# A change to a kernel

A Trainium2 kernel in raw Bass. Each change is traced through the code before it is run; then its result is given, and at the end why.

## The inputs

From the reference program:

~~~python
kernel_name = 'mk_sandwich_d1_jaxref_r4_c83c6a'
~~~

The reference program's inputs, by name, type and shape:

~~~text
L0_attn_x: float32 [1, 4096, 512]
L0_attn_A_log: float32 [512, 16]
L0_attn_D_skip: float32 [512]
L0_attn_W_x: float32 [512, 96]
L0_attn_W_dt: float32 [64, 512]
L0_attn_b_dt: float32 [512]
L0_ffn_gate_w: float32 [512, 8]
L0_ffn_w1: float32 [8, 512, 2048]
L0_ffn_b1: float32 [8, 2048]
L0_ffn_w2: float32 [8, 2048, 512]
L0_ffn_b2: float32 [8, 512]
L0_ffn_wd: float32 [8, 512, 32]
L0_ffn_wu: float32 [8, 32, 512]
L0_ffn_sw1: float32 [512, 2048]
L0_ffn_sb1: float32 [2048]
L0_ffn_sw2: float32 [2048, 512]
L0_ffn_sb2: float32 [512]
L0_ffn_swd: float32 [512, 32]
L0_ffn_swu: float32 [32, 512]
~~~

## The kernel

This version passes the check below. Parts that the changes do not touch are left out, as marked.

~~~python
from contextlib import ExitStack
import concourse.bass as bass
from concourse import mybir
F32 = mybir.dt.float32
F32R = mybir.dt.float32r
I32 = mybir.dt.int32
ALU = mybir.AluOpType
ACT = mybir.ActivationFunctionType
AXX = mybir.AxisListType.X
P = 128
T, D = 4096, 512
NS, RANK = 16, 64
DT = D // P
CH = 512
CT = CH // P
NCH = T // CH
NT = T // P
E, K = 8, 2
# ... lines 19 to 23 left out
def after(eng, sem, value):
    if isinstance(value, int) and value <= 0:
        return
    eng.wait_ge(sem, value)
def pass_gate(eng, sem, value, gate):
    after(eng, sem, value)
    eng.sem_inc(gate, 1)
def in_pairs(eng, body, first, last, peel=1):
# ... lines 32 to 34 left out
    with eng.Fori(first + peel, last) as i:
# ... lines 36 to 41 left out
def staged(eng, *stages):
# ... lines 43 to 47 left out
    in_pairs(eng, body, 0, NCH // 2, 2)
    for c in range(NCH, NCH + max(lag for lag, _ in stages)):
        for lag, f in stages:
            if c - lag < NCH:
                f((c - lag) // 2, (c - lag) % 2)
def prepare(nc, sem, const, x, A_log, D_skip, W_x, W_dt, b_dt, dt_d, dtx_d, bc_d, sk_d):
    ident, A_neg, eps = const["ident"], const["A_neg"], const["eps"]
    NX = RANK + 2 * NS
    with ExitStack() as ctx:
        def sb(name, shape, dt=F32):
            return ctx.enter_context(nc.sbuf_tensor(name, shape, dt))
# ... lines 59 to 63 left out
        alog = sb("alog", [P, DT, NS])
        dsk = sb("dsk", [P, DT])
        xin, xn, xnT = two("xin", [P, CT, D]), two("xn", [P, CT, D]), two("xnT", [P, DT, CH])
        st, mv = two("st", [P, CT, 6]), two("mv", [P, CT, 2])
        sd, rstd, nmr = two("sd", [P, CT]), two("rstd", [P, CT]), two("nmr", [P, CT])
        xpT = two("xpT", [NX, CH])
        au = two("au", [P, DT, CH])
        w1 = two("w1", [P, DT, CH])
        lg = two("lg", [P, DT, CH])
        rz = two("rz", [P, DT, CH])
        dx = two("dx", [P, DT, CH])
        sk = two("sk", [P, DT, CH])
        psT = [ctx.enter_context(nc.psum_tensor(f"a_psT{q}", [P, CH], F32)) for q in range(2)]
        psX = ctx.enter_context(nc.psum_tensor("a_psX", [P, CH], F32))
        psZ = ctx.enter_context(nc.psum_tensor("a_psZ", [P, DT, CH], F32))
# ... lines 79 to 82 left out
        s_st, s_mv, s_sd, s_rs, s_nm = (sem(f"a_{n}") for n in ("stats", "meanvar", "std", "rstd", "nmr"))
        s_xn, s_xT, s_xnT, s_xp, s_xpT, s_z = (
            sem(f"a_{n}") for n in ("normed", "transposed", "xnT", "xp", "xpT", "z"))
        s_rz, s_az, s_u, s_w1, s_lg, s_d, s_a, s_n, s_dt, s_dx, s_sk = (
            sem(f"a_{n}") for n in ("z_out", "absz", "u", "w1", "ln", "w1_less_1", "relu_ln", "rest", "dt", "dtx", "skip"))
        g_sp, g_pool, g_dve = (sem(f"a_gate_{n}") for n in ("sp", "pool", "dve"))
        s_out = [sem(f"a_stored{q}") for q in range(2)]
        STORES = 5 * 16
        block = ctx.enter_context(nc.Block("prepare"))
        @block.sync
        def _(sp):
            def load(i, q):
                c = i * 2 + q
                pass_gate(sp, s_xn, (c - 1) * CT, g_sp)
                sp.dma_start(xin[q][:, :, :], x[bass.ds(c * CH, CH), :].rearrange("(t p) d -> p t d", p=P))\
                    .then_inc(s_xin[q], 16)
            def store(i, q):
                c = i * 2 + q
                cols = bass.ds(c * CH, CH)
                pass_gate(sp, s_xpT, c + 1, g_sp)
                sp.dma_start(bc_d[:, cols], xpT[q][RANK:NX, :]).then_inc(s_out[q], 16)
                pass_gate(sp, s_sk, (c + 1) * DT, g_sp)
                sp.dma_start(sk_d[:, :, cols].rearrange("a p t -> p a t"), sk[q][:, :, :]).then_inc(s_out[q], 16)
                pass_gate(sp, s_dt, c + 1, g_sp)
                sp.dma_start(dt_d[:, :, cols].rearrange("a p t -> p a t"), lg[q][:, :, :]).then_inc(s_out[q], 16)
                pass_gate(sp, s_dx, c + 1, g_sp)
                for h in range(2):
                    sp.dma_start(dtx_d[2 * h:2 * h + 2, :, cols].rearrange("a p t -> p a t"),
                                 dx[q][:, 2 * h:2 * h + 2, :]).then_inc(s_out[q], 16)
            staged(sp, (0, load), (3, store))
            for q in range(2):
                sp.wait_ge(s_out[q], STORES * NCH // 2)
        @block.gpsimd
        def _(pool):
# ... lines 117 to 122 left out
            def skip(i, q):
# ... lines 124 to 126 left out
                for d in range(DT):
                    nc.gpsimd.tensor_scalar(sk[q][:, d, :], xnT[q][:, d, :], dsk[:, d:d + 1], None, ALU.mult)\
# ... lines 129 to 138 left out
        def _(act):
            with nc.allow_non_contiguous_dma(reason="512 biases and skips"):
                act.dma_start(bdt[:, :], b_dt.rearrange("(t p) -> p t", p=P)).then_inc(s_w, 16)
                act.dma_start(dsk[:, :], D_skip.rearrange("(t p) -> p t", p=P)).then_inc(s_w, 16)
            act.dma_start(wx[:, :, :], W_x.rearrange("(t p) n -> p t n", p=P)).then_inc(s_w, 16)
            act.dma_start(wdt[:, :], W_dt).then_inc(s_w, 16)
            act.dma_start(alog[:, :, :], A_log.rearrange("(t p) n -> p t n", p=P)).then_inc(s_alog, 16)
# ... lines 146 to 149 left out
            def norm(i, q):
                c = i * 2 + q
                act.wait_ge(s_mv, (c + 1) * CT)
                nc.scalar.activation(sd[q][:, :], mv[q][:, :, 1], ACT.Sqrt, bias=eps[:, :]).then_inc(s_sd, 1)
                act.wait_ge(s_nm, c + 1)
                after(act, s_xT, (c - 1) * DT)
                for t in range(CT):
                    nc.scalar.activation(xn[q][:, t, :], xin[q][:, t, :], ACT.Identity, bias=nmr[q][:, t:t + 1],
                                         scale=rstd[q][:, t:t + 1]).then_inc(s_xn, 1)
            def project(i, q):
# ... lines 160 to 163 left out
                nc.scalar.copy(xpT[q][:, :], psX[0:NX, :]).then_inc(s_xpT, 1)
            def decay(i, q):
# ... lines 166 to 170 left out
                nc.scalar.activation(au[q][:, :, :], au[q][:, :, :], ACT.Exp, scale=-1.0).then_inc(s_u, 1)
# ... lines 172 to 177 left out
            staged(act, (2, decay), (0, norm), (1, project), (2, log))
        @block.vector
        def _(dve):
            dve.wait_ge(s_ea, 1)
            nc.vector.tensor_scalar(A_neg[:, :, :], A_neg[:, :, :], -1.0, None, ALU.mult).then_inc(s_A, 1)
            dve.wait_ge(s_w, 64)
            def stats(i, q):
                c = i * 2 + q
                dve.wait_ge(s_xin[q], (i + 1) * 16)
                for t in range(CT):
                    nc.vector.bn_stats(st[q][:, t, :], xin[q][:, t, :]).then_inc(s_st, 1)
                after(dve, s_sd, c - 1)
                for t in range(CT):
                    pass_gate(dve, s_st, c * CT + t + 1, g_dve)
                    nc.vector.bn_aggr(mv[q][:, t, :], st[q][:, t, :]).then_inc(s_mv, 1)
            def scale(i, q):
# ... lines 194 to 196 left out
                nc.vector.reciprocal(rstd[q][:, :], sd[q][:, :]).then_inc(s_rs, 1)
                dve.wait_ge(s_rs, c + 1)
                dve.wait_ge(s_mv, (c + 1) * CT)
                nc.vector.scalar_tensor_tensor(nmr[q][:, :], mv[q][:, :, 0], -1.0, rstd[q][:, :], ALU.mult, ALU.mult)\
                    .then_inc(s_nm, 1)
            def evacuate(i, q):
                c = i * 2 + q
                after(dve, s_xp, c - 1)
                after(dve, s_dx, c - 1)
                after(dve, s_sk, (c - 1) * DT)
                for t in range(DT):
                    dve.wait_ge(s_xT, c * DT + t + 1)
                    nc.vector.tensor_copy(xnT[q][:, t, :], psT[t % 2][:, :]).then_inc(s_xnT, 1)
            def take_z(i, q):
                c = i * 2 + q
                dve.wait_ge(s_z, c + 1)
                after(dve, s_dt, c - 1)
                for t in range(DT):
                    nc.vector.tensor_scalar(rz[q][:, t, :], psZ[:, t, :], bdt[:, t:t + 1], None, ALU.add)\
                        .then_inc(s_rz, 1)
            def one_plus(i, q):
                c = i * 2 + q
                dve.wait_ge(s_u, c + 1)
                after(dve, s_n, c - 1)
                nc.vector.tensor_scalar(w1[q][:, :, :], au[q][:, :, :], 1.0, None, ALU.add).then_inc(s_w1, 1)
            def logs(i, q):
                c = i * 2 + q
                dve.wait_ge(s_lg, c + 1)
                nc.vector.tensor_scalar(w1[q][:, :, :], w1[q][:, :, :], -1.0, None, ALU.add).then_inc(s_d, 1)
                nc.vector.scalar_tensor_tensor(rz[q][:, :, :], rz[q][:, :, :], 0.0, lg[q][:, :, :], ALU.max, ALU.add)\
                    .then_inc(s_a, 1)
            def product(i, q):
                c = i * 2 + q
                dve.wait_ge(s_dt, c + 1)
                nc.vector.tensor_tensor(dx[q][:, :, :], lg[q][:, :, :], xnT[q][:, :, :], ALU.mult).then_inc(s_dx, 1)
            staged(dve, (2, take_z), (0, stats), (3, product), (1, evacuate), (0, scale), (2, one_plus), (2, logs))
        @block.tensor
        def _(pe):
            pe.wait_ge(s_ident, 1)
            pe.wait_ge(s_w, 64)
            def body(i, q):
                c = i * 2 + q
                pe.wait_ge(s_xn, (c + 1) * CT)
                for d in range(DT):
                    after(pe, s_xnT, c * DT + d - 1)
                    for t in range(CT):
                        last = nc.tensor.transpose(psT[d % 2][:, t * P:(t + 1) * P],
                                                   xn[q][:, t, d * P:(d + 1) * P], ident[:, :])
                    last.then_inc(s_xT, 1)
                after(pe, s_xpT, c)
                for d in range(DT):
                    pe.wait_ge(s_xnT, c * DT + d + 1)
                    last = nc.tensor.matmul(psX[0:NX, :], wx[:, d, :], xnT[q][:, d, :],
                                            start=(d == 0), stop=(d == DT - 1))
                last.then_inc(s_xp, 1)
                pe.wait_ge(s_xpT, c + 1)
                after(pe, s_rz, c * DT)
                for d in range(DT):
                    last = nc.tensor.matmul(psZ[:, d, :], wdt[:, d * P:(d + 1) * P], xpT[q][0:RANK, :],
                                            start=True, stop=True)
                last.then_inc(s_z, 1)
# ... lines 258 to 270 stand in the diff
    ident, A_neg, eps, mv1 = const["ident"], const["A_neg"], const["eps"], const["mv_x1"]
    PASSES, UNITS = NCH * DT, NCH * NU
    with ExitStack() as ctx:
        def sb(name, shape, dt=F32):
# ... lines 275 to 284 stand in the diff
        yo = two("yo", [P, CT, D])
        st, mv = sb("b_st", [P, CT, 6]), sb("b_mv", [P, CT, 2])
# ... lines 287 to 300 stand in the diff
        s_out = [sem(f"b_stored{q}") for q in range(2)]
# ... lines 302 to 326 stand in the diff
                after(sp, s_x1, c * CT)
                sp.dma_start(xr[:, :, :], rows(x, c)).then_inc(s_xr, 16)
            def store(c):
# ... lines 330 to 369 stand in the diff
                after(act, s_yn, c * CT)
                nc.scalar.copy(ys[:, :, d * P:(d + 1) * P], psY[:, :, :]).then_inc(s_ys, 1)
            def std(c):
                act.wait_ge(s_mv, (c + 1) * CT)
                nc.scalar.activation(sd[:, :], mv[:, :, 1], ACT.Sqrt, bias=eps[:, :]).then_inc(s_sd, 1)
            def norm(c, t):
                act.wait_ge(s_nm, c + 1)
                after(act, s_out[c % 2], c // 2 * 16)
                nc.scalar.activation(yo[c % 2][:, t, :], ys[:, t, :], ACT.Identity, bias=nmr[:, t:t + 1],
                                     scale=rstd[:, t:t + 1]).then_inc(s_yn, 1)
# ... lines 380 to 401 stand in the diff
                norm(NCH - 1, t)
        @block.vector
# ... lines 404 to 427 stand in the diff
            def aggregate(c):
                after(dve, s_sd, c)
                dve.wait_ge(s_st, (c + 1) * CT)
                for t in range(CT):
                    nc.vector.bn_aggr(mv[:, t, :], st[:, t, :]).then_inc(s_mv, 1)
            def scale(c):
                dve.wait_ge(s_sd, c + 1)
                after(dve, s_yn, c * CT)
                nc.vector.reciprocal(rstd[:, :], sd[:, :]).then_inc(s_rs, 1)
                dve.wait_ge(s_rs, c + 1)
                nc.vector.scalar_tensor_tensor(nmr[:, :], mv[:, :, 0], -1.0, rstd[:, :], ALU.mult, ALU.mult)\
                    .then_inc(s_nm, 1)
            def residual(c, t):
                if t == 0:
                    dve.wait_ge(s_xr, (c + 1) * 16)
                dve.wait_ge(s_yn, c * CT + t + 1)
                nc.vector.tensor_tensor(yo[c % 2][:, t, :], yo[c % 2][:, t, :], xr[:, t, :], ALU.add).then_inc(s_x1, 1)
            def stats_x1(c, t):
                dve.wait_ge(s_x1, c * CT + t + 1)
                nc.vector.bn_stats(st2[:, t, :], yo[c % 2][:, t, :]).then_inc(s_st2, 1)
            def aggregate_x1(c):
# ... lines 449 to 467 stand in the diff
                    if k in (22, 23, 24, 25):
                        stats_x1(c - 1, k - 22)
                    if k == 26:
                        aggregate_x1(c - 1)
            for t in range(CT):
                stats(NCH - 1, t)
            aggregate(NCH - 1)
            scale(NCH - 1)
            for t in range(CT):
                residual(NCH - 1, t)
            for t in range(CT):
                stats_x1(NCH - 1, t)
            aggregate_x1(NCH - 1)
        @block.gpsimd
# ... lines 482 to 514 stand in the diff
                                            skip_group_check=True)
                last.then_inc(s_y, 1)
            def add_skip(s):
                loaded(pe, s)
                for t in range(CT):
                    last = nc.tensor.matmul(psY[:, t, :], sk[s % 2][:, t * P:(t + 1) * P], ident[:, :],
                                            start=False, stop=True, is_transpose=True, skip_group_check=True)
                last.then_inc(s_yc, 1)
            for g in range(UNITS):
                add(g)
                if g % NS == NS - 1:
                    add_skip(g // NS)
J = FC + 1
BT = 4
SB = T // (BT * P)
ST = SLOTS // P
EB = ((0, 2), (2, 4), (6, 4))
PIECES = 4 + 2 * FC
L3 = 3 * LR
RING = 4
FRONT = (2, 6, 10, 14)
HOT = 4
PICKED = 4 + 6 * K
LEAD, TRAIL = 3, 2
def experts(nc, sem, const, w, x1_d, xt_d, sh_d, y_d):
    ident, eps, mv1 = const["ident"], const["eps"], const["mv_x1"]
    wgt, row_g = const["wgt"], const["row_g"]
    with ExitStack() as ctx:
        def sb(name, shape, dt=F32, where=ctx):
            return where.enter_context(nc.sbuf_tensor(name, shape, dt))
        W1h, W1l = sb("W1h", [P, FC, DT, P], F32R), sb("W1l", [P, FC, DT, P], F32R)
        W2h, W2l = sb("W2h", [P, FC, D], F32R), sb("W2l", [P, FC, D], F32R)
        L1h, L1l = sb("L1h", [P, DT, P], F32R), sb("L1l", [P, DT, P], F32R)
        L2 = sb("L2", [L3, D], F32R)
        X = [(sb(f"X{n}h", [P, DT, r], F32R), sb(f"X{n}l", [P, DT, r], F32R)) for n, r in (("a", 512), ("b", 512))]
        h32 = sb("h32", [P, 512])
        hh = [sb(f"hh{q}", [P, 512], F32R) for q in range(2)]
        hl = [sb(f"hl{q}", [P, 512], F32R) for q in range(2)]
        raw = [sb(f"raw{q}", [P, 512]) for q in range(RING)]
        xrow = [sb(f"xrow{q}", [P, D]) for q in range(2)]
        yst = [sb(f"yst{q}", [P, D]) for q in range(2)]
        b2bc = sb("b2bc", [P, D])
        lg = sb("lg", [P, NT, E])
        b1T = sb("b1T", [P, (E + 1) * FC])
        b1e = sb("b1e", [P, FC])
        graw = sb("graw", [P, DT, E])
        rs1, nm1 = sb("rs1", [P, NT]), sb("nm1", [P, NT])
        slot_tok = sb("slot_tok", [P, E * ST])
        idx = sb("idx", [P, ST], I32)
        rt = ExitStack()
        OH = sb("OH", [P, K, NT, E], F32, rt)
        RA = sb("RA", [P, K, NT, E], F32, rt)
        RB = sb("RB", [P, K, NT, E], F32, rt)
        U, ones = sb("U", [P, P], F32, rt), sb("ones", [P, P], F32, rt)
        m8, r8, w8 = sb("m8", [P, NT], F32, rt), sb("r8", [P, NT], F32, rt), sb("w8", [P, E], F32, rt)
        mx, pos = sb("mx", [P, K, NT], F32, rt), sb("pos", [P, K, NT], F32, rt)
        tok, tok_f = sb("tok", [P, NT], I32, rt), sb("tok_f", [P, NT], F32, rt)
        count_i = RA[:, :, :, :].rearrange("p k t e -> p (k t e)").bitcast(I32)[:, 0:P]
        count_f = U
        late = RB[:, 1, :, :].rearrange("p t e -> p (t e)").bitcast(I32)
        row_i = late[:, 0:K * NT].rearrange("p (k t) -> p k t", k=K)
        hl_i = late[:, K * NT:3 * K * NT].rearrange("p (h k t) -> p h k t", h=2, k=K)
# ... lines 577 to 579 left out
        X.append((sb("Xch", [P, DT, 256], F32R), sb("Xcl", [P, DT, 256], F32R)))
        low1 = [xrow[0][:, k * P:(k + 1) * P] for k in range(HOT)]
        high1 = [xrow[1][:, k * P:k * P + E * ST] for k in range(HOT)]
        psH = [ctx.enter_context(nc.psum_tensor(f"c_psH{q}", [P, 512], F32)) for q in range(2)]
        psT = [ctx.enter_context(nc.psum_tensor(f"c_psT{q}", [P, DT, P], F32)) for q in range(2)]
        psY = [ctx.enter_context(nc.psum_tensor(f"c_psY{t}", [P, D], F32)) for t in range(BT)]
# ... lines 586 to 603 left out
        g_sp, g_pool, g_pe, g_act, g_dve = (sem(f"c_gate_{n}") for n in ("sp", "pool", "pe", "act", "dve"))
        block = ctx.enter_context(nc.Block("experts"))
# ... lines 606 to 612 left out
        def piece(wset, w_):
            W1, W2, WD, WU = wset
            r = raw[w_ % RING]
            if w_ < 2:
                a = slice(2 * w_, 2 * w_ + 2)
# ... lines 618 to 621 left out
            if w_ < 4:
                a = slice((w_ - 2) * 256, (w_ - 1) * 256)
# ... lines 624 to 639 left out
        def _(sp):
            def load_chunk(s, wset, j):
                for w_ in pieces_of(j):
                    pass_gate(sp, s_wlo, s * PIECES + w_ - RING + 1, g_sp)
                    src, view = piece(wset, w_)[:2]
                    if w_ in (2, 3):
                        for g in range(2):
                            sp.dma_start(view[g * LR:(g + 1) * LR, :], src).then_inc(s_raw[w_ % RING], 16)
                        view = view[2 * LR:L3, :]
                    sp.dma_start(view, src).then_inc(s_raw[w_ % RING], 16)
# ... lines 650 to 673 left out
            def bias2(e, at):
                pass_gate(sp, s_yev, at["t0"], g_sp)
                sp.dma_start(b2bc[:, :], w["b2"][bass.ds(e, 1), :].rearrange("o d -> (o d)").partition_broadcast(P))\
# ... lines 677 to 679 left out
            sp.dma_start(b2bc[:, :], w["sb2"].partition_broadcast(P)).then_inc(s_b2, 16)
# ... lines 681 to 683 left out
            for j in range(J):
                load_chunk(0, SHARED_W, j)
                if j - 2 in FRONT:
                    row_in(1, FRONT.index(j - 2))
                if j - 4 in FRONT:
                    row_out(1, FRONT.index(j - 4))
# ... lines 690 to 712 left out
        def _(act):
            def convert(s, w_, used=None):
# ... lines 715 to 718 left out
                nc.scalar.copy(hi, view).then_inc(s_whi, 1)
            def convert_chunk(s, j, old=None):
                for w_ in pieces_of(j):
                    convert(s, w_, None if old is None else old["B"] * J + j + 1)
# ... lines 723 to 728 left out
            def x_hi(at, xb, used, t):
# ... lines 730 to 732 left out
                nc.scalar.copy(X[xb][0][:, :, t * P:(t + 1) * P], psT[t % 2][:, :, :]).then_inc(s_xhi, 1)
            def run(at, b1, logits=False, nxt=None, wset=None, lead=False, extra=None):
                G, n = at["B"] * J, at["n"]
                for j in range(J):
                    if lead and j + LEAD < J:
                        convert_chunk(0, j + LEAD)
                    if nxt and nxt[3] and j + 1 in FRONT:
                        nxt[3](FRONT.index(j + 1))
                    act.wait_ge(s_mm1, G + j + 1)
                    after(act, s_hlo, G + j)
                    if j == 0:
                        nc.scalar.activation(h32[0:L3, 0:n * P], psH[0][0:L3, 0:n * P], ACT.Gelu).then_inc(s_gelu, 1)
                        if logits:
                            nc.scalar.copy(h32[L3:L3 + E, :], psH[0][L3:L3 + E, :]).then_inc(s_lT, 1)
# ... lines 747 to 751 left out
                    if nxt and j - 1 in FRONT and FRONT.index(j - 1) < nxt[0]["n"]:
                        x_hi(*nxt[:3], FRONT.index(j - 1))
# ... lines 754 to 763 left out
            nc.scalar.copy(L1h[:, :, L3:L3 + E], graw[:, :, :]).then_inc(s_ghi, 1)
# ... lines 765 to 769 left out
            nc.scalar.copy(b1T[:, 0:E * FC], psH[0][:, 0:E * FC]).then_inc(s_b1, 1)
            act.wait_ge(s_bt, 2)
            nc.scalar.copy(b1T[:, E * FC:], psH[1][:, 0:FC]).then_inc(s_b1, 1)
# ... lines 773 to 788 left out
            def expert_blocks(e, last=False):
# ... lines 790 to 792 left out
                nc.scalar.copy(b1e[:, :], b1T[:, bass.ds(e * FC, FC)]).then_inc(s_b1e, 1)
# ... lines 794 to 859 left out
        def _(dve):
            def x_lo(at, xb, t):
                dve.wait_ge(s_xhi, at["t0"] + t + 1)
                cols = slice(t * P, (t + 1) * P)
                nc.vector.tensor_tensor(X[xb][1][:, :, cols], psT[t % 2][:, :, :], X[xb][0][:, :, cols].bitcast(F32),
                                        ALU.subtract).then_inc(s_xlo, 1)
            def run(at, bias_count, logits=False, nxt=None, extra=None):
                G, n = at["B"] * J, at["n"]
                for j in range(J):
                    a = (slice(0, P), slice(0, n * P))
                    after(dve, s_mm2, G + j - 1 if j >= 2 else G)
                    dve.wait_ge(s_gelu, G + j + 1)
                    if j == 0:
                        two, third = ((slice(*r), a[1]) for r in ((0, 2 * LR), (2 * LR, L3)))
                        nc.vector.tensor_copy(hh[0][two], h32[two])
                        nc.vector.tensor_copy(hl[0][third], h32[third]).then_inc(s_hhi, 1)
                        dve.wait_ge(s_hhi, G + 1)
                        nc.vector.tensor_tensor(hh[0][third], h32[third], hl[0][third].bitcast(F32), ALU.subtract)\
                            .then_inc(s_hlo, 1)
                    else:
                        nc.vector.tensor_copy(hh[j % 2][a], h32[a]).then_inc(s_hhi, 1)
                        dve.wait_ge(s_hhi, G + j + 1)
# ... lines 882 to 887 left out
                    if nxt and j - 1 in FRONT and FRONT.index(j - 1) < nxt[0]["n"]:
                        x_lo(*nxt, FRONT.index(j - 1))
# ... lines 890 to 892 left out
                dve.wait_ge(s_mm2, G + J)
# ... lines 894 to 897 left out
            count = [0]
            def step(ins):
                count[0] += 1
                ins.then_inc(s_v, 1)
                dve.wait_ge(s_v, count[0])
# ... lines 903 to 912 left out
            def probabilities():
# ... lines 914 to 916 left out
                step(v.tensor_tensor(lg[:, :, :], lg[:, :, :], over_e(r8[:, :]), ALU.mult))
            def pick(k):
                step(v.tensor_reduce(wgt[:, k, :], lg[:, :, :], AXX, ALU.max))
                step(v.tensor_tensor(RB[:, k, :, :], lg[:, :, :], over_e(wgt[:, k, :]), ALU.is_equal))
                step(v.tensor_tensor(RB[:, k, :, :], RB[:, k, :, :], w8b, ALU.mult))
                step(v.tensor_reduce(mx[:, k, :], RB[:, k, :, :], AXX, ALU.max))
                step(v.tensor_tensor(OH[:, k, :, :], RB[:, k, :, :], over_e(mx[:, k, :]), ALU.is_equal))
                if k + 1 < K:
                    step(v.scalar_tensor_tensor(lg[:, :, :], OH[:, k, :, :], -2.0, lg[:, :, :], ALU.mult, ALU.add))
                else:
                    assert count[0] == PICKED
# ... lines 928 to 933 left out
            def sums(k):
                for e in range(E):
                    step(v.tensor_tensor_scan(RA[:, k, :, e], ones[:, 0:NT], RB[:, k, :, e], 0.0, ALU.mult, ALU.add))
            def places():
# ... lines 938 to 941 left out
                step(v.tensor_tensor(RA[:, :, :, :], RA[:, :, :, :], OH[:, :, :, :], ALU.mult))
                step(v.tensor_reduce(pos[:, :, :].rearrange("p k t -> p (k t)"),
                                     RA[:, :, :, :].rearrange("p k t e -> p (k t) e"), AXX, ALU.add))
            def table_rows():
                keep, row, far = (RB[:, 0, i * 8:(i + 1) * 8, :].rearrange("p (k a) e -> p k (a e)", k=K)
                                  for i in range(3))
                step(v.tensor_scalar(keep, pos[:, :, :], float(CAP), None, ALU.is_lt))
                step(v.tensor_tensor(wgt[:, :, :], wgt[:, :, :], keep, ALU.mult))
                for k in range(K):
                    step(v.tensor_scalar(row[:, k, :], mx[:, k, :], -float(SLOTS), float(E * SLOTS + k * CAP),
                                         ALU.mult, ALU.add))
                step(v.tensor_tensor(row, row, pos[:, :, :], ALU.add))
                step(v.tensor_tensor(far, row, keep, ALU.mult))
                step(v.tensor_copy(row_g[:, :, :], far))
                step(v.tensor_scalar(far, keep, -float(E * SLOTS), float(E * SLOTS), ALU.mult, ALU.add))
# ... lines 957 to 965 left out
            def find_slots():
                dve.wait_ge(s_rows, 1)
                for g in range(K * NT):
# ... lines 969 to 972 left out
                    v.tensor_scalar(high1[g % HOT], count_f[:, 0:E * ST], hl_f[:, 0, k, t:t + 1], tok_f[:, t:t + 1],
                                    ALU.is_equal, ALU.mult).then_inc(s_high, 1)
# ... lines 975 to 981 left out
            nc.vector.scalar_tensor_tensor(nm1[:, :], mv1[:, :, 0], -1.0, rs1[:, :], ALU.mult, ALU.mult)\
# ... lines 983 to 1007 left out
        def _(pe):
# ... lines 1009 to 1025 left out
            def run(at, xb, s, logits=False, nxt=None, extra=None):
                G, n = at["B"] * J, at["n"]
                Xh, Xl = X[xb]
                cols = slice(0, n * P)
                def up(j):
                    pe.wait_ge(s_wlo, s * PIECES + (4 if j == 0 else 4 + 2 * j))
                    after(pe, s_gelu, G + j - 1 if j >= 2 else G)
# ... lines 1033 to 1041 left out
                    products(psH[j % 2][:, cols], [((wh[:, d, :], wl[:, d, :]), (Xh[:, d, cols], Xl[:, d, cols]))
                                                   for d in range(DT)]).then_inc(s_mm1, 1)
                def down(j):
                    if j == 0:
                        after(pe, s_yev, at["t0"])
                    pe.wait_ge(s_hlo, G + j + 1)
                    for t in range(n):
                        c = slice(t * P, (t + 1) * P)
# ... lines 1050 to 1058 left out
                for j in range(J):
# ... lines 1060 to 1067 left out
                    if nxt and j in FRONT and FRONT.index(j) < nxt["n"]:
                        t = FRONT.index(j)
# ... lines 1070 to 1107 left out
def combine(nc, sem, const, x1_d, sh_d, y_d, out):
    wgt, row_g, eps = const["wgt"], const["row_g"], const["eps"]
    N, G = 6, 2
    NG = NT // G
    with ExitStack() as ctx:
        def ring(name, *shape):
            return [ctx.enter_context(nc.sbuf_tensor(f"d_{name}{q}", [P, G, *shape], F32)) for q in range(N)]
        y0, y1, shr, x1r = ring("y0", D), ring("y1", D), ring("sh", D), ring("x1", D)
        st, mv, sd, rs, nm = ring("st", 6), ring("mv", 2), ring("sd"), ring("rs"), ring("nm")
        s_g0, s_g1, s_l, s_o = ([sem(f"d_{n}{q}") for q in range(N)]
                                for n in ("first_gathered", "second_gathered", "loaded", "stored"))
        s_a, s_b, s_c, s_st, s_mv, s_sd, s_rs, s_nm, s_n, s_x = (
            sem(f"d_{n}") for n in ("w0y0", "w1y1", "sum", "stats", "meanvar", "std", "rstd", "nmr", "normed", "x2"))
        block = ctx.enter_context(nc.Block("combine"))
        @block.sync
        def _(sp):
            def rows(a, g):
                return a[g * G * P:(g + 1) * G * P, :].rearrange("(t p) d -> p t d", p=P)
            def store(g):
                sp.wait_ge(s_x, (g + 1) * G)
                sp.dma_start(rows(out, g), y0[g % N][:, :, :]).then_inc(s_o[g % N], 16)
            for g in range(NG):
                q = g % N
                after(sp, s_x, (g - N + 1) * G)
# ... lines 1132 to 1135 left out
            for g in range(NG - N + 2, NG):
                store(g)
            for q in range(N):
                sp.wait_ge(s_o[q], len(range(q, NG, N)) * 16)
        @block.gpsimd
        def _(pool):
            for g in range(NG):
                q = g % N
                after(pool, s_o[q], g // N * 16)
                for k, (dst, s_g) in enumerate(((y0, s_g0), (y1, s_g1))):
                    for t in range(G):
                        nc.gpsimd.indirect_dma_start(
                            out=dst[q][:, t, :], out_offset=None, in_=y_d[:, :],
                            in_offset=bass.IndirectOffsetOnAxis(ap=row_g[:, k, g * G + t:g * G + t + 1], axis=0),
                            bounds_check=E * SLOTS - 1).then_inc(s_g[q], 16)
        @block.scalar
        def _(act):
            def weigh(g):
                q = g % N
                act.wait_ge(s_g0[q], (g // N + 1) * G * 16)
                for t in range(G):
                    nc.scalar.mul(y0[q][:, t, :], y0[q][:, t, :], wgt[:, 0, g * G + t:g * G + t + 1]).then_inc(s_a, 1)
            def norm(g):
                q = g % N
                act.wait_ge(s_mv, (g + 1) * G)
                nc.scalar.activation(sd[q][:, :], mv[q][:, :, 1], ACT.Sqrt, bias=eps[:, :]).then_inc(s_sd, 1)
                act.wait_ge(s_nm, g + 1)
                for t in range(G):
                    nc.scalar.activation(y0[q][:, t, :], y0[q][:, t, :], ACT.Identity, bias=nm[q][:, t:t + 1],
                                         scale=rs[q][:, t:t + 1]).then_inc(s_n, 1)
            for g in range(NG):
                weigh(g)
                if g >= 1:
                    norm(g - 1)
            norm(NG - 1)
        @block.vector
        def _(dve):
            v = nc.vector
            def add(g):
                q = g % N
                dve.wait_ge(s_g1[q], (g // N + 1) * G * 16)
                for t in range(G):
                    dve.wait_ge(s_a, g * G + t + 1)
                    v.scalar_tensor_tensor(y0[q][:, t, :], y1[q][:, t, :], wgt[:, 1, g * G + t:g * G + t + 1],
                                           y0[q][:, t, :], ALU.mult, ALU.add).then_inc(s_b, 1)
                dve.wait_ge(s_l[q], (g // N + 1) * 32)
                for t in range(G):
                    dve.wait_ge(s_b, g * G + t + 1)
                    v.scalar_tensor_tensor(y0[q][:, t, :], shr[q][:, t, :], 0.2, y0[q][:, t, :], ALU.mult, ALU.add)\
                        .then_inc(s_c, 1)
                for t in range(G):
                    dve.wait_ge(s_c, g * G + t + 1)
                    v.bn_stats(st[q][:, t, :], y0[q][:, t, :]).then_inc(s_st, 1)
                for t in range(G):
                    dve.wait_ge(s_st, g * G + t + 1)
                    v.bn_aggr(mv[q][:, t, :], st[q][:, t, :]).then_inc(s_mv, 1)
            def scale(g):
                q = g % N
                dve.wait_ge(s_sd, g + 1)
                v.reciprocal(rs[q][:, :], sd[q][:, :]).then_inc(s_rs, 1)
                dve.wait_ge(s_rs, g + 1)
                v.scalar_tensor_tensor(nm[q][:, :], mv[q][:, :, 0], -1.0, rs[q][:, :], ALU.mult, ALU.mult)\
                    .then_inc(s_nm, 1)
            def residual(g):
                q = g % N
                for t in range(G):
                    dve.wait_ge(s_n, g * G + t + 1)
                    v.tensor_tensor(y0[q][:, t, :], y0[q][:, t, :], x1r[q][:, t, :], ALU.add).then_inc(s_x, 1)
            for g in range(NG):
                add(g)
                if g >= 1:
                    scale(g - 1)
                if g >= 2:
                    residual(g - 2)
            scale(NG - 1)
            residual(NG - 2)
            residual(NG - 1)
_INS = dict(x="L0_attn_x", A_log="L0_attn_A_log", D_skip="L0_attn_D_skip", W_x="L0_attn_W_x", W_dt="L0_attn_W_dt",
            b_dt="L0_attn_b_dt", gate="L0_ffn_gate_w", w1="L0_ffn_w1", b1="L0_ffn_b1", w2="L0_ffn_w2", b2="L0_ffn_b2",
            wd="L0_ffn_wd", wu="L0_ffn_wu", sw1="L0_ffn_sw1", sb1="L0_ffn_sb1", sw2="L0_ffn_sw2", sb2="L0_ffn_sb2",
            swd="L0_ffn_swd", swu="L0_ffn_swu")
def program(nc, a, out):
    with ExitStack() as ctx:
        def sem(name):
            return ctx.enter_context(nc.semaphore(name))
        def dram(name, shape, dt=F32):
            return nc.dram_tensor(name, shape, dt).ap()
        dt_d, dtx_d = dram("dt_d", (DT, P, T)), dram("dtx_d", (DT, P, T))
        bc_d, sk_d = dram("bc_d", (2 * NS, T)), dram("sk_d", (DT, P, T))
        x1_d, xt_d, sh_d = dram("x1_d", (T, D)), dram("xt_d", (T, D)), dram("sh_d", (T, D))
        y_d = dram("y_d", (E * SLOTS, D))
        const = {n: ctx.enter_context(nc.sbuf_tensor(n, s, d)) for n, s, d in (
# ... lines 1228 to 1235 stand in the diff
def kernel(**inputs):
    import numpy as np
    import concourse.bacc as bacc
    from concourse.bass_utils import run_bass_kernel_spmd
    nc = bacc.Bacc("TRN2", target_bir_lowering=False, num_devices=1)
    arrays = {short: np.ascontiguousarray(inputs[name]) for short, name in _INS.items()}
    arrays["x"] = arrays["x"].reshape(T, D)
    arrays = {f"in_{short}": v for short, v in arrays.items()}
    aps = {n[3:]: nc.dram_tensor(n, v.shape, F32, kind="ExternalInput").ap() for n, v in arrays.items()}
    out = nc.dram_tensor("out", (T, D), F32, kind="ExternalOutput").ap()
    program(nc, aps, out)
    r = run_bass_kernel_spmd(nc, [arrays], core_ids=[0])
    return r.results[0]["out"].reshape(1, T, D)
~~~

## The check

Each version is built for the chip and then run in the instruction-level simulator with its race detector on. The run must end, and the outputs must be finite and agree with the reference within bounds. A version can fail by a data race, a semaphore race, a deadlock, NaN or inf, wrong values, a read of memory that it has not written, or a refusal by the build. The simulator fills memory that was never written with NaN and refuses most reads of bytes that still belong to an earlier tile. The race detector takes semaphore waits and drains, with what follows from them, as order. Queue order serves between TensorE's matmuls and transposes, except in the row-tile case below; on another engine it does not order a compute instruction's write after an earlier compute instruction's read, whatever the distance. It also counts as data races, when nothing orders them, two engines on one PSUM bank and 32-partition quadrant, reads included; two matmuls from different row tiles of one tiling mode into one bank and quadrant; and two Pool instructions in which different Q7 cores both read or both write the same 16 partitions, the cores being counted from each operand's start partition. A wait on an engine's compute instruction covers its earlier compute instructions. Most reads of SBUF or PSUM bytes last written under another tensor's name are refused, padding included.

## Change 1, to the kernel above

~~~diff
--- before.py
+++ after.py
@@ -258,13 +258,15 @@
             staged(pe, (1, body))
 NU = NS * DT
 POOL_N = (0, 3, 6, 8, 11, 14)
-U_RING, H_RING, PR_RING = 5, 8, 4
+NP = len(POOL_N)
+COLUMN = POOL_N + tuple(n for n in range(NS) if n not in POOL_N)
+U_RING, PR_RING = 5, 6
 U_LEAD = 3
-TG = 4
-def pool_drives(g):
+TG, NG, T_RING = 2, NS // 2, 9
+def pool_weighs(g):
     return g % NS in POOL_N
 def pool_count(g):
-    return g // NS * len(POOL_N) + sum(n < g % NS for n in POOL_N)
+    return g // NS * NP + sum(n < g % NS for n in POOL_N)
 def dve_count(g):
     return g - pool_count(g)
 def scan(nc, sem, const, x, dt_d, dtx_d, bc_d, sk_d, x1_d):
@@ -275,10 +277,10 @@
             return ctx.enter_context(nc.sbuf_tensor(name, shape, dt))
         def two(name, shape):
             return [sb(f"{name}{q}", shape) for q in range(2)]
-        Bt, Ct = sb("Bt", [P, NS, CH]), sb("Ct", [P, NS, CH])
+        tab = [sb(f"tab{k}", [P, 2, TG, CH]) for k in range(T_RING)]
         dts, dtx, sk = two("dts", [P, CH]), two("dtxs", [P, CH]), two("sks", [P, CH])
         u = [sb(f"u{k}", [P, CH]) for k in range(U_RING)]
-        h = sb("h", [P, H_RING, CH])
+        h = sb("h", [P, NP, CH])
         pr = [sb(f"pr{k}", [P, CH]) for k in range(PR_RING)]
         carry = sb("carry", [P, NU])
         ys, xr = sb("ys", [P, CT, D]), sb("xr", [P, CT, D])
@@ -287,14 +289,13 @@
         st2 = sb("b_st2", [P, CT, 6])
         sd, rstd, nmr = sb("b_sd", [P, CT]), sb("b_rstd", [P, CT]), sb("b_nmr", [P, CT])
         psA = [ctx.enter_context(nc.psum_tensor(f"b_psA{q}", [P, CH], F32)) for q in range(2)]
-        psX = ctx.enter_context(nc.psum_tensor("b_psX", [P, CH], F32))
         psY = ctx.enter_context(nc.psum_tensor("b_psY", [P, CT, P], F32))
         s_ld = [sem(f"b_pass_loaded{q}") for q in range(2)]
-        s_tab = [sem(f"b_tables_loaded{j}") for j in range(NS // TG)]
+        s_tab = [sem(f"b_tables_loaded{k}") for k in range(T_RING)]
         s_xr = sem("b_residual_loaded")
         s_c0 = sem("b_carry_zero")
-        s_dA, s_px, s_uv, s_up, s_h, s_ca, s_p, s_y, s_yc = (
-            sem(f"b_{n}") for n in ("dA", "dtx_in_psum", "u_of_dve", "u_of_pool", "h", "carries", "hC",
+        s_dA, s_u, s_h, s_cd, s_cp, s_pd, s_pp, s_y, s_yc = (
+            sem(f"b_{n}") for n in ("dA", "u", "h", "carry_of_psum", "carries_of_ring", "hC_of_dve", "hC_of_pool",
                                     "y_added", "pass_added"))
         s_ys, s_st, s_mv, s_sd, s_rs, s_nm, s_yn, s_x1, s_st2, s_mv1 = (
             sem(f"b_{n}") for n in ("y_out", "stats", "meanvar", "std", "rstd", "nmr", "normed", "x1", "stats2", "meanvar_x1"))
@@ -302,25 +303,29 @@
         block = ctx.enter_context(nc.Block("scan"))
         def loaded(eng, s):
             eng.wait_ge(s_ld[s % 2], (s // 2 + 1) * 48)
-        def table_loaded(eng, g):
-            if g % NU < NS:
-                eng.wait_ge(s_tab[g % NS // TG], (g // NU + 1) * 32)
+        def table(g):
+            G = g // NU * NG + g % NS // TG
+            return tab[G % T_RING], s_tab[G % T_RING], (G // T_RING + 1) * 32
+        def column(g):
+            return g % NU // NS * NS + COLUMN.index(g % NS)
         @block.sync
         def _(sp):
             def load_pass(s):
                 c, d, q = s // DT, s % DT, s % 2
                 cols = slice(c * CH, (c + 1) * CH)
-                after(sp, s_p, (s - 1) * NS)
                 after(sp, s_yc, s - 1)
                 sp.dma_start(dts[q][:, :], dt_d[d, :, cols]).then_inc(s_ld[q], 16)
                 sp.dma_start(dtx[q][:, :], dtx_d[d, :, cols]).then_inc(s_ld[q], 16)
                 sp.dma_start(sk[q][:, :], sk_d[d, :, cols]).then_inc(s_ld[q], 16)
-            def load_tables(c, j):
-                cols, n = slice(c * CH, (c + 1) * CH), slice(j * TG, (j + 1) * TG)
-                after(sp, s_p, (c - 1) * NU + (DT - 1) * NS + (j + 1) * TG if c else 0)
-                sp.dma_start(Bt[:, n, :], bc_d[n, cols].partition_broadcast(P)).then_inc(s_tab[j], 16)
-                sp.dma_start(Ct[:, n, :], bc_d[NS + j * TG:NS + (j + 1) * TG, cols].partition_broadcast(P))\
-                    .then_inc(s_tab[j], 16)
+            def load_table(G):
+                c, j = G // NG, G % NG
+                old = G - T_RING
+                if old >= 0:
+                    sp.wait_ge(s_y, old // NG * NU + (DT - 1) * NS + (old % NG + 1) * TG)
+                for k in range(2):
+                    src = bc_d[k * NS + j * TG:k * NS + (j + 1) * TG, c * CH:(c + 1) * CH]
+                    sp.dma_start(tab[G % T_RING][:, k, :, :], src.partition_broadcast(P))\
+                        .then_inc(s_tab[G % T_RING], 16)
             def rows(a, c):
                 return a[c * CH:(c + 1) * CH, :].rearrange("(t p) d -> p t d", p=P)
             def load_residual(c):
@@ -330,40 +335,41 @@
                 sp.wait_ge(s_x1, (c + 1) * CT)
                 sp.dma_start(rows(x1_d, c), yo[c % 2][:, :, :]).then_inc(s_out[c % 2], 16)
             load_pass(0)
-            for j in range(NS // TG):
-                load_tables(0, j)
+            for G in range(T_RING):
+                load_table(G)
             load_pass(1)
             load_residual(0)
             for s in range(1, PASSES):
                 if s + 1 < PASSES:
                     load_pass(s + 1)
-                if s % DT == 2 and s > DT:
+                if s % DT == 1 and s > DT:
                     store(s // DT - 1)
                     load_residual(s // DT)
-                if s % DT == DT - 1 and s + 1 < PASSES:
-                    for j in range(NS // TG):
-                        load_tables(s // DT + 1, j)
+                if s % DT == DT - 1:
+                    for G in range(s // DT * NG + T_RING, min((s // DT + 1) * NG + T_RING, NCH * NG)):
+                        load_table(G)
             store(NCH - 1)
             for q in range(2):
                 sp.wait_ge(s_out[q], 16 * NCH // 2)
         @block.scalar
         def _(act):
             def decay(g):
-                s, n = g // NS, g % NS
+                s, n, old = g // NS, g % NS, g - 2
                 if n == 0:
                     loaded(act, s)
-                after(act, s_h, g - 1)
+                if old >= 0 and pool_weighs(old):
+                    act.wait_ge(s_h, old + 1)
+                if old >= 0 and not pool_weighs(old):
+                    act.wait_ge(s_pd, dve_count(old) + 1)
+                    nc.scalar.copy(carry[:, column(old):column(old) + 1], psA[g % 2][:, CH - 1:CH]).then_inc(s_cd, 1)
+                    act.wait_ge(s_cd, dve_count(old) + 1)
                 nc.scalar.activation(psA[g % 2][:, :], dts[s % 2][:, :], ACT.Exp,
                                      scale=A_neg[:, s % DT, n:n + 1]).then_inc(s_dA, 1)
-            def keep(g):
-                k, o = g % NU, g % H_RING
-                act.wait_ge(s_h, g + 1)
-                nc.scalar.copy(carry[:, k - 3:k + 1], h[:, o - 3:o + 1, CH - 1:CH].rearrange("p a b -> p (a b)"))\
-                    .then_inc(s_ca, 1)
-            def spread(s):
-                loaded(act, s)
-                after(act, s_uv, dve_count(s * NS))
-                nc.scalar.copy(psX[:, :], dtx[s % 2][:, :]).then_inc(s_px, 1)
+            def keep(s, o):
+                k = s % DT * NS
+                act.wait_ge(s_h, s * NS + POOL_N[o + 2] + 1)
+                nc.scalar.copy(carry[:, k + o:k + o + 3], h[:, o:o + 3, CH - 1:CH].rearrange("p a b -> p (a b)"))\
+                    .then_inc(s_cp, 1)
             def take(s):
                 c, d = s // DT, s % DT
                 act.wait_ge(s_yc, s + 1)
@@ -380,22 +386,21 @@
             act.wait_ge(s_c0, 1)
             decay(0)
             decay(1)
-            spread(0)
             for g in range(UNITS):
                 s, n, c, k = g // NS, g % NS, g // NU, g % NU
                 if g + 2 < UNITS:
                     decay(g + 2)
-                if g % 4 == 3:
-                    keep(g)
-                if n == 14 and s + 1 < PASSES:
-                    spread(s + 1)
-                if n == 4 and s > 0:
+                if n == 7:
+                    keep(s, 0)
+                if n == 15:
+                    keep(s, 3)
+                if n == 0 and s > 0:
                     take(s - 1)
                 if c > 0:
-                    if k == 10:
+                    if k == 7:
                         std(c - 1)
-                    if k in (13, 14, 15, 17):
-                        norm(c - 1, (13, 14, 15, 17).index(k))
+                    if k in (12, 13, 14, 15):
+                        norm(c - 1, (12, 13, 14, 15).index(k))
             take(PASSES - 1)
             std(NCH - 1)
             for t in range(CT):
@@ -404,24 +409,28 @@
         def _(dve):
             nc.vector.memset(carry[:, :], 0.0).then_inc(s_c0, 1)
             dve.wait_ge(s_c0, 1)
-            def drive(g):
-                s, n = g // NS, g % NS
-                dve.wait_ge(s_px, s + 1)
-                table_loaded(dve, g)
-                after(dve, s_h, g - U_RING + 1)
-                nc.vector.tensor_tensor(u[g % U_RING][:, :], psX[:, :], Bt[:, n, :], ALU.mult).then_inc(s_uv, 1)
             def recur(g):
-                k = g % NU
+                k, q = column(g), g % 2
                 dve.wait_ge(s_dA, g + 1)
-                if pool_drives(g):
-                    dve.wait_ge(s_up, pool_count(g) + 1)
+                dve.wait_ge(s_u, g + 1)
+                if pool_weighs(g):
+                    i = pool_count(g)
+                    after(dve, s_pp, i - NP + 1)
+                    after(dve, s_cp, i // 3 - 1)
+                    if g >= NU:
+                        dve.wait_ge(s_cp, (i - NP * DT) // 3 + 1)
+                    out = h[:, i % NP, :]
                 else:
-                    dve.wait_ge(s_uv, dve_count(g) + 1)
-                after(dve, s_p, g - H_RING + 1)
-                if g >= H_RING:
-                    dve.wait_ge(s_ca, (g - H_RING) // 4 + 1)
-                nc.vector.tensor_tensor_scan(h[:, g % H_RING, :], psA[g % 2][:, :], u[g % U_RING][:, :],
+                    if g >= NU:
+                        dve.wait_ge(s_cd, dve_count(g - NU) + 1)
+                    out = psA[q][:, :]
+                nc.vector.tensor_tensor_scan(out, psA[q][:, :], u[g % U_RING][:, :],
                                              carry[:, k:k + 1], ALU.mult, ALU.add).then_inc(s_h, 1)
+            def weigh(g):
+                dve.wait_ge(s_h, g + 1)
+                after(dve, s_y, g - PR_RING + 1)
+                nc.vector.tensor_tensor(pr[g % PR_RING][:, :], psA[g % 2][:, :], table(g)[0][:, 1, g % TG, :], ALU.mult)\
+                    .then_inc(s_pd, 1)
             def stats(c, t):
                 dve.wait_ge(s_ys, (c + 1) * DT)
                 nc.vector.bn_stats(st[:, t, :], ys[:, t, :]).then_inc(s_st, 1)
@@ -449,19 +458,17 @@
                 dve.wait_ge(s_st2, (c + 1) * CT)
                 for t in range(CT):
                     nc.vector.bn_aggr(mv1[:, c * CT + t, :], st2[:, t, :]).then_inc(s_mv1, 1)
-            if not pool_drives(0):
-                drive(0)
             for g in range(UNITS):
                 c, k = g // NU, g % NU
-                if g + 1 < UNITS and not pool_drives(g + 1):
-                    drive(g + 1)
                 recur(g)
+                if not pool_weighs(g):
+                    weigh(g)
                 if c > 0:
-                    if k in (5, 6, 7, 8):
-                        stats(c - 1, k - 5)
-                    if k == 9:
+                    if k in (3, 4, 5, 6):
+                        stats(c - 1, k - 3)
+                    if k == 7:
                         aggregate(c - 1)
-                    if k == 12:
+                    if k == 11:
                         scale(c - 1)
                     if k in (18, 19, 20, 21):
                         residual(c - 1, k - 18)
@@ -482,33 +489,37 @@
         def _(pool):
             def drive(g):
                 s, n = g // NS, g % NS
-                if n == POOL_N[0]:
+                tg, s_t, count = table(g)
+                if n == 0:
                     loaded(pool, s)
-                if g % NU < NS:
-                    pool.wait_ge(s_tab[n // TG], (g // NU + 1) * 32)
+                if g % NU < NS and n % TG == 0:
+                    pool.wait_ge(s_t, count)
                 after(pool, s_h, g - U_RING + 1)
-                nc.gpsimd.tensor_tensor(u[g % U_RING][:, :], dtx[s % 2][:, :], Bt[:, n, :], ALU.mult).then_inc(s_up, 1)
+                nc.gpsimd.tensor_tensor(u[g % U_RING][:, :], dtx[s % 2][:, :], tg[:, 0, n % TG, :], ALU.mult)\
+                    .then_inc(s_u, 1)
             def weigh(g):
-                n = g % NS
-                table_loaded(pool, g)
+                i = pool_count(g)
                 pool.wait_ge(s_h, g + 1)
                 after(pool, s_y, g - PR_RING + 1)
-                nc.gpsimd.tensor_tensor(pr[g % PR_RING][:, :], h[:, g % H_RING, :], Ct[:, n, :], ALU.mult)\
-                    .then_inc(s_p, 1)
+                nc.gpsimd.tensor_tensor(pr[g % PR_RING][:, :], h[:, i % NP, :], table(g)[0][:, 1, g % TG, :], ALU.mult)\
+                    .then_inc(s_pp, 1)
             for g in range(U_LEAD):
-                if pool_drives(g):
-                    drive(g)
+                drive(g)
             for g in range(UNITS):
-                if g + U_LEAD < UNITS and pool_drives(g + U_LEAD):
+                if g + U_LEAD < UNITS:
                     drive(g + U_LEAD)
-                weigh(g)
+                if pool_weighs(g):
+                    weigh(g)
         @block.tensor
         def _(pe):
             def add(g):
                 s, n = g // NS, g % NS
                 if n == 0:
                     after(pe, s_ys, s)
-                pe.wait_ge(s_p, g + 1)
+                if pool_weighs(g):
+                    pe.wait_ge(s_pp, pool_count(g) + 1)
+                else:
+                    pe.wait_ge(s_pd, dve_count(g) + 1)
                 for t in range(CT):
                     last = nc.tensor.matmul(psY[:, t, :], pr[g % PR_RING][:, t * P:(t + 1) * P], ident[:, :],
                                             start=(n == 0 and t == 0), stop=False, is_transpose=True,
@@ -1228,8 +1239,14 @@
             ("ident", [P, P], F32), ("eps", [P, 1], F32), ("mv_x1", [P, NT, 2], F32),
             ("wgt", [P, K, NT], F32), ("row_g", [P, K, NT], I32))}
         with nc.sbuf_tensor("A_neg", [P, DT, NS], F32) as const["A_neg"]:
-            prepare(nc, sem, const, a["x"], a["A_log"], a["D_skip"], a["W_x"], a["W_dt"], a["b_dt"],
+            own = []
+            def sem_of_prepare(name):
+                own.append(nc.alloc_semaphore(name=name))
+                return own[-1]
+            prepare(nc, sem_of_prepare, const, a["x"], a["A_log"], a["D_skip"], a["W_x"], a["W_dt"], a["b_dt"],
                     dt_d, dtx_d, bc_d, sk_d)
+            nc.clear_and_free_semaphores(own)
+            nc.all_engine_barrier()
             scan(nc, sem, const, a["x"], dt_d, dtx_d, bc_d, sk_d, x1_d)
         experts(nc, sem, const, a, x1_d, xt_d, sh_d, y_d)
         combine(nc, sem, const, x1_d, sh_d, y_d, out)
~~~

### Trace

1. Hunks in order.
 - Constants: `POOL_N` now picks the units that Pool weighs; new `NP`=6, `COLUMN`, `PR_RING`=6, `TG`=2, `NG`=8, `T_RING`=9; `H_RING` goes.
 - Buffers: `Bt`/`Ct` become nine `tab{k}`; `h` has 6 slots, `pr` 6; PSUM `psX` goes.
 - Semaphores: `s_tab` per ring slot; `s_u`, `s_cd`, `s_cp`, `s_pd`, `s_pp` replace `s_px`, `s_uv`, `s_up`, `s_ca`, `s_p`.
 - SP: `load_table(G)`, store at `s % DT == 1`.
 - ACT: `decay` may copy a carry out of `psA`; `keep(s, o)`; `take`, `std`, `norm` move.
 - DVE: `recur` scans into `h` or in place into `psA`; `weigh` added; stats move.
 - Pool drives every unit and weighs six of sixteen; PE picks `s_pp` or `s_pd`.
 - `program`: the semaphores of prepare are cleared and freed.

2. Space and operands. `tab` costs 9·2·2·512·4 = 73728 B against 65536; `h` loses 4096 and `pr` gains 4096, so growth is 8192 B. Listed scan buffers come to about 155 KB per partition, well under the usable 208 KiB. Scan PSUM is `psA` twice and `psY`. Scan and `weigh` each take one tensor from PSUM (`psA`) and one from SBUF; the Trainium skill allows VectorE at most one PSUM tensor input, and the fp32 output meets its 4-byte write rule. Pool touches only `dtx`, `tab`, `u`, `h`, `pr`, all SBUF.

3. Can the in-place scan and ACT meet in one bank? Unit 1 (DVE-weighed): `decay(1)` writes `psA[1]`, s_dA=2. `recur(1)` waits `s_dA` 2 and `s_u` 2, scans into `psA[1]`, s_h=2. `weigh(1)` waits `s_h` 2, reads `psA[1]`, s_pd=1. `decay(3)`, old=1, waits `s_pd` `dve_count(1) + 1` = 0+1, copies column 511, then waits its own `s_cd` before Exp overwrites. For old=0, Pool-weighed, `psA[0]` is only read by the scan, so `s_h` ≥ 1 suffices. Meanwhile DVE on unit 2 is in bank 0. Each hand-over between ACT and DVE has a wait.

4. Is the carry right? `COLUMN` = 0,3,6,8,11,14,1,2,4,…, so Pool units have columns 0–5 of each pass. `keep(s,0)` at n=7 waits s_h ≥ 16s+7, covering units 0,3,6; `keep(s,3)` at n=15 waits 16s+15, covering 8,11,14. Six slots per pass make i%6 the pass's index, matching `h[:, o:o + 3]`. `recur(64)`: i=24, wait `(24-24)//3+1` = 1, the first keep. `recur(72)`: i=27, wait 2. `recur(65)`: wait `s_cd` ≥ `dve_count(1)+1` = 1, raised in `decay(3)`. Chunk 0 reads the memset zeros, with DVE waiting on `s_c0` and ACT too. ACT's overwrite of a column follows `s_h`, hence the scan that read it. The last two units save no carry, and none is needed.

5. `h` reuse: i=6 needs `s_pp` ≥ 1 (weigh of i=0) and `s_cp` ≥ `6//3-1` = 1. i=9 needs `s_pp` ≥ 4 and `s_cp` ≥ 2, the keep at n=15 of pass 0. The slot's two readers are both covered.

6. `u` and `pr` rings. `drive(5)` waits s_h ≥ 1, scan 0, before refilling `u[0]`. `pr[6%6]` waits s_y ≥ 1, add 0, on whichever engine weighs. PE's `dve_count(g)+1` or `pool_count(g)+1` names exactly unit g. Two engines fill `pr`, but each fill follows the add of the old occupant.

7. Tables. DVE `weigh` reads the C half with no `s_tab` wait: does anything order it? `recur(g)` waits `s_u` ≥ g+1, and Pool's `drive(g)`, or `drive(g-1)` for odd n, waited `count` = 32 per load, covering both DMAs. Later passes follow the same Pool wait. Reload: G=9 (old 0) waits s_y ≥ 0+48+2 = 50, add of unit 49, the last reader of units 0 and 1's table; G=16 (old 7) waits 64; G=63 (old 54, chunk 6, j=6) waits 384+48+14 = 446. Loops: G 0–8 first, then 9–16 at s=3, 17–24 at s=7, 57–63 at s=27, none at s=31. Each G once. The wait for G=9 is 64 on slot 0, whose second load it is. The increments of a later load follow the adds, so they also follow Pool's earlier wait.

8. The removed `after(sp, s_p, (s - 1) * NS)`: `s_yc` ≥ s-1 means `add_skip(s-2)`, after every add of pass s-2, hence after its decays and drives. `dts`, `dtx` and `sk` may be refilled. DVE no longer reads `dtx`.

9. Deadlock at pass ends. PE `add(16)` waits s_ys ≥ 1; `take(0)` runs at ACT g=16 after `decay(18)`, which needs only s_h ≥ 17. `recur(16)` needs s_pp ≥ 1 and s_cp ≥ 1, both from pass 0. `take(0)` needs `s_yc` 1, from pass-0 units alone. No cycle appears. `weigh(17)` needs s_y ≥ 12, also pass 0.

10. Chunk tail, chunk 1 (k from g=64). `take(3)` at k=0 raises s_ys to 4; DVE stats at k=3..6 wait 4. Aggregate k=7, std at ACT k=7 after `decay(73)`, whose old unit k=7 DVE weighs before aggregating. DVE scale at k=11 waits `s_sd`; its unit's decay was issued at ACT k=9. Norms at 12–15 precede `take(4)` at k=16, whose `after(act, s_yn, c * CT)` needs 4, exactly met. Had a norm stayed at 17, this would stick.

11. SP at s=5: `load_pass(6)` comes first, then `store(0)` waits s_x1 4, from residuals at k=18..21 in pass 5, which needs nothing later from SP. At s=7 `load_pass(8)` precedes the table waits, the last for s_y 128, all from pass 7 and before. `load_residual(1)` precedes residual(1) in chunk 2. Last trip s=31 loads nothing, then `store(7)`.

12. Semaphore clear. `own` is cleared after prepare's `Block` exits, and `nc.all_engine_barrier()` follows before scan. Can an increment be pending? SP ends by waiting all stores; input loads are consumed by waits. Scan reuses prepare's SBUF under new names with no printed semaphore wait between the two, so the working version needs an ordered block end; the printed lines do not show how it or the clear call is built. This stays a residual risk rather than a finding.

13. Names: no remaining printed reference to `psX`, `Bt`, `Ct`, `s_p` or `H_RING`; the `NG` inside `combine` is local. Values: y = h·C and the last column is the carry, both taken before the bank is overwritten.

14. Forecast: nothing found fails. The riskiest access is the in-place PSUM scan with ACT's carry copy, closed by `act.wait_ge(s_pd, dve_count(old) + 1)`. The clear and free of the semaphores is the remaining doubt. The version should pass.

Verdict before the run: it passes the check (chance of passing: 82 in 100).

### Result

The version passed the check. It also gave the right result on a Trainium2 chip.

## Why change 1 passed

A near version deadlocked:

~~~text
DeadlockException: Deadlock detected!
simulate(): machine quiescent with 17 timeline(s) still parked — deadlock:
  core 0 I-1208: parked on SemWait { wait: SyncWait { sync_type: semaphore, id: 129, ant_name: Some("b_x1"), wait_mode: sem_ge_imm, wait_value: Some(4), wait_reg: None }, receive_overhead_ns: 0 }
  core 0 I-1791: parked on SemWait { wait: SyncWait { sync_type: semaphore, id: 128, ant_name: Some("b_normed"), wait_mode: sem_ge_imm, wait_value: Some(4), wait_reg: None }, receive_overhead_ns: 8 }
[cut]
~~~

From that version to this one:

~~~diff
--- before.py
+++ after.py
@@ -398,8 +398,8 @@
                     take(s - 1)
                 if c > 0:
-                    if k == 10:
+                    if k == 7:
                         std(c - 1)
-                    if k in (13, 14, 15, 17):
-                        norm(c - 1, (13, 14, 15, 17).index(k))
+                    if k in (12, 13, 14, 15):
+                        norm(c - 1, (12, 13, 14, 15).index(k))
             take(PASSES - 1)
             std(NCH - 1)
@@ -465,9 +465,9 @@
                     weigh(g)
                 if c > 0:
-                    if k in (5, 6, 7, 8):
-                        stats(c - 1, k - 5)
-                    if k == 9:
+                    if k in (3, 4, 5, 6):
+                        stats(c - 1, k - 3)
+                    if k == 7:
                         aggregate(c - 1)
-                    if k == 12:
+                    if k == 11:
                         scale(c - 1)
                     if k in (18, 19, 20, 21):
~~~

The place most easily broken is ACT's order of `take` and `norm` in a chunk after the first. This change moves `take(s - 1)` from `n == 4` to `n == 0`. At k=16 of chunk 1, ACT therefore runs `take(4)`, which meets `after(act, s_yn, c * CT)`, that is `s_yn` ≥ 4. Only ACT's own `norm` raises `s_yn`, so all four norms must be issued earlier on that queue. `if k in (12, 13, 14, 15):` does that.

The near version kept `(13, 14, 15, 17)`. Only three norms precede k=16, so ACT waits for 4 with `s_yn` at 3, and the fourth norm stands behind the wait. The message fits: I-1791 is parked on `b_normed` ≥ 4, likely this `take`, and I-1208 on `b_x1` ≥ 4, likely SP's `store(0)`. DVE then likely stops for lack of `decay(83)`, before the residual at k=21. The kernel before the change was safe with a norm at 17 because its `take` came at k=20.

The earlier `std`, `stats`, `aggregate` and `scale` advance the chain that feeds the norms; the near version with only the norms moved was not run. The rule is from the code: an in-order queue cannot wait for an increment that only its own later instruction makes.

The trace in hindsight. The forecast was right. Step 10 decided it: it showed the four norms before `take(4)` and said a norm left at 17 would stick, as the near version did. Step 4 is false in "The last two units save no carry": unit 510 has n=14 and its carry is copied by `keep(31, 3)` at g=511; only unit 511 saves none. The conclusion there stands. Step 13 is false that no printed reference to `psX` remains: `prepare` keeps its own local `psX`, and only the one in `scan` is gone. Step 8's "DVE no longer reads `dtx`" names the wrong engine: before the change DVE read `psX`, and ACT's removed `spread` read `dtx`. Neither slip alters the verdict. Step 12 rested in part on left-out lines for prepare's input loads and on the unprinted inside of the clear call. The pass settles that doubt for this check, and the chip run gave the right result as well.

To carry over. When a change moves a waiting step earlier in an engine's unrolled loop, check at its new trip that every increment it needs from that same engine has already been issued there.
